# Staging the eight early adapter-delta groups in idle `h_ring` slots instead of the two-slot `stage` buffer

A Trainium2 kernel in raw Bass, reviewed for correctness before it was run.

## The reference

~~~python
import numpy as np
import jax
import jax.numpy as jnp
def _softmax(x, axis=-1):
    return jax.nn.softmax(x, axis=axis)
def _gelu(x):
    return jax.nn.gelu(x, approximate=True)
def _silu(x):
    return jax.nn.silu(x)
def _sigmoid(x):
    return jax.nn.sigmoid(x)
def _layernorm(x, axis=-1, eps=1e-05):
    m = jnp.mean(x, axis=axis, keepdims=True)
    v = jnp.var(x, axis=axis, keepdims=True)
    return (x - m) / jnp.sqrt(v + eps)
def _scatter_add(tgt, idx, src, axis=0):
    return tgt.at[idx].add(src)
def _segment_sum(src, seg, n):
    return jax.ops.segment_sum(src, seg, n)
kernel_name = 'mk_cond_seq_d2_seqx_r2_f8a922'
def setup_inputs(seed: int=0):
    np.random.seed(seed)
    _w = jnp.asarray
    def _rec_inputs():
        import jax
        import jax.numpy as jnp
        _rk = jax.random.key(seed)
        x = -0.0003929 + 0.9999 * jax.random.normal(jax.random.fold_in(_rk, 1), (2, 2048, 512), jnp.float32)
        _lenS = 2048 - jax.random.randint(jax.random.fold_in(_rk, 7), (2,), 0, max(1, 2048 // 4) + 1, jnp.int32)
        _lenS2 = 2048 - jax.random.randint(jax.random.fold_in(_rk, 8), (2,), 0, max(1, 2048 // 4) + 1, jnp.int32)
        cond_256 = -0.0209273 + 1.04763 * jax.random.normal(jax.random.fold_in(_rk, 11), (2, 128), jnp.float32)
        return (x, cond_256)
    x, cond_256 = _rec_inputs()
    def _L0_cond_setup():
        import jax, jax.numpy as jnp
        import numpy as np
        EPS = 1e-06
        def act_quant(x):
            scale = 127.0 / jnp.clip(jnp.max(jnp.abs(x), axis=-1, keepdims=True), 1e-05, None)
            return jnp.clip(jnp.round(x * scale), -128.0, 127.0) / scale
        def weight_quant(w):
            scale = 1.0 / jnp.clip(jnp.mean(jnp.abs(w)), 1e-05, None)
            return jnp.clip(jnp.round(w * scale), -1.0, 1.0) / scale
        key = jax.random.key(seed)
        k0, k1, k2, k3, k4 = jax.random.split(key, 5)
        B, S, D, FF, C = (4, 2048, 512, 2048, 128)
        return {'x': jax.random.normal(k0, (B, S, D), jnp.float32), 'cond': jax.random.normal(k1, (B, C), jnp.float32), 'norm_w': jax.random.normal(k2, (D, C), jnp.float32) * 0.02, 'up_w': jax.random.normal(k3, (2 * FF, D), jnp.float32) * 0.02, 'down_w': jax.random.normal(k4, (D, FF), jnp.float32) * 0.02}
    _L0_cond_all = _L0_cond_setup()
    _L0_cond_in = {k: v for k, v in _L0_cond_all.items() if k in ('norm_w', 'up_w', 'down_w')}
    del _L0_cond_all
    def _L1_cond_setup():
        import jax, jax.numpy as jnp
        import numpy as np
        DIM = 512
        BN = 128
        H = 128
        DELTA_SCALE = 0.1
        key = jax.random.key(seed)
        ks = jax.random.split(key, 10)
        B, L = (16, 1024)
        def init(k, shape, fan_in):
            bound = 1.0 / np.sqrt(fan_in)
            return jax.random.uniform(k, shape, jnp.float32, -bound, bound)
        return {'x': jax.random.normal(ks[0], (B, L, DIM), jnp.float32), 'h_lang': jax.random.normal(ks[1], (B, H), jnp.float32), 'Wd': init(ks[2], (BN, DIM), DIM), 'bd': init(ks[3], (BN,), DIM), 'Wu': init(ks[4], (DIM, BN), BN), 'bu': init(ks[5], (DIM,), BN), 'Wdd': init(ks[6], (BN * DIM, H), H), 'bdd': init(ks[7], (BN * DIM,), H), 'Wdu': init(ks[8], (DIM * BN, H), H), 'bdu': init(ks[9], (DIM * BN,), H)}
    _L1_cond_all = _L1_cond_setup()
    _L1_cond_in = {k: v for k, v in _L1_cond_all.items() if k in ('Wd', 'bd', 'Wu', 'bu', 'Wdd', 'bdd', 'Wdu', 'bdu')}
    del _L1_cond_all
    return {'x': x, 'cond_256': cond_256, 'L0_cond_norm_w': _L0_cond_in['norm_w'], 'L0_cond_up_w': _L0_cond_in['up_w'], 'L0_cond_down_w': _L0_cond_in['down_w'], 'L1_cond_Wd': _L1_cond_in['Wd'], 'L1_cond_bd': _L1_cond_in['bd'], 'L1_cond_Wu': _L1_cond_in['Wu'], 'L1_cond_bu': _L1_cond_in['bu'], 'L1_cond_Wdd': _L1_cond_in['Wdd'], 'L1_cond_bdd': _L1_cond_in['bdd'], 'L1_cond_Wdu': _L1_cond_in['Wdu'], 'L1_cond_bdu': _L1_cond_in['bdu']}
def reference(x, cond_256, L0_cond_norm_w, L0_cond_up_w, L0_cond_down_w, L1_cond_Wd, L1_cond_bd, L1_cond_Wu, L1_cond_bu, L1_cond_Wdd, L1_cond_bdd, L1_cond_Wdu, L1_cond_bdu):
    import jax
    import jax.numpy as jnp
    def _L0_cond_ref(x, cond, norm_w, up_w, down_w):
        import jax, jax.numpy as jnp
        import numpy as np
        EPS = 1e-06
        def act_quant(x):
            scale = 127.0 / jnp.clip(jnp.max(jnp.abs(x), axis=-1, keepdims=True), 1e-05, None)
            return jnp.clip(jnp.round(x * scale), -128.0, 127.0) / scale
        def weight_quant(w):
            scale = 1.0 / jnp.clip(jnp.mean(jnp.abs(w)), 1e-05, None)
            return jnp.clip(jnp.round(w * scale), -1.0, 1.0) / scale
        scale = cond @ norm_w.T + 1.0
        ms = jnp.mean(x * x, axis=-1, keepdims=True)
        h = x * (scale[:, None, :] * jax.lax.rsqrt(ms + EPS))
        u = h @ up_w.T
        val, gate = jnp.split(u, 2, axis=-1)
        h = val * jax.nn.gelu(gate, approximate=False)
        hq = h + jax.lax.stop_gradient(act_quant(h) - h)
        wq = down_w + jax.lax.stop_gradient(weight_quant(down_w) - down_w)
        y = hq @ wq.T
        return y + x
    def _L1_cond_ref(x, h_lang, Wd, bd, Wu, bu, Wdd, bdd, Wdu, bdu):
        import jax, jax.numpy as jnp
        import numpy as np
        DIM = 512
        BN = 128
        H = 128
        DELTA_SCALE = 0.1
        B, L, D = x.shape
        dWd = ((h_lang @ Wdd.T + bdd) * DELTA_SCALE).reshape(B, BN, D)
        dWu = ((h_lang @ Wdu.T + bdu) * DELTA_SCALE).reshape(B, D, BN)
        Wd_b = Wd + dWd
        Wu_b = Wu + dWu
        down = jax.nn.relu(jnp.einsum('bld,bnd->bln', x, Wd_b) + bd)
        up = jnp.einsum('bln,bdn->bld', down, Wu_b) + bu
        return x + up
    x = _L0_cond_ref(x, cond_256, L0_cond_norm_w, L0_cond_up_w, L0_cond_down_w)
    x = _L1_cond_ref(x, cond_256, L1_cond_Wd, L1_cond_bd, L1_cond_Wu, L1_cond_bu, L1_cond_Wdd, L1_cond_bdd, L1_cond_Wdu, L1_cond_bdu)
    return x
_drawn_inputs = setup_inputs
def setup_inputs(seed=0):
    import zlib
    import numpy as np
    out = dict(_drawn_inputs(seed))
    spreads = {}
    factors = {'L1_cond_bd': 5.074}
    for name, (base, spread) in spreads.items():
        noise = np.random.default_rng([zlib.crc32(name.encode()), seed]).standard_normal(out[name].shape)
        drawn = base * np.exp(spread * noise) if base else spread * noise
        out[name] = jnp.asarray(drawn.astype(out[name].dtype))
    for name, factor in factors.items():
        out[name] = (out[name] * factor).astype(out[name].dtype)
    return out
~~~

## The kernel before

This version passed the check below.

Parts that the change does not touch are left out, as marked.

~~~python
from contextlib import ExitStack
import numpy as np
import concourse.bass as bass
from concourse import mybir
from concourse.alu_op_type import AluOpType as ALU
F32 = mybir.dt.float32
F16 = mybir.dt.float16
F8 = mybir.dt.float8e4
I32 = mybir.dt.int32
ACT = mybir.ActivationFunctionType
AX_X = mybir.AxisListType.X
AR = bass.bass_isa.ReduceOp
P = 128
B, S, D = 2, 2048, 512
FF = 2048
H = 128
BN = 128
TB = 512
NT = TB // P
NB = B * S // TB
KD = D // P
NP = FF // P
UW = 2 * P
TS = 2 * TB
NSB = NB // 2
NQ = NSB * NP
EPS_RMS = 1e-6
EPS_QUANT = 1e-5
DELTA_SCALE = 0.1
Q_UNIT = 2.0 ** -24
W_UNIT = 2.0 ** -9
EXP_MASK = 0x7F800000
RSQRT_SEED = 0x5F3759DF
NEWTON = 3
U_EXP, X_EXP = 14, 8
NG_HALF = BN * D // (4 * 512)
NG = 2 * NG_HALF
B11, T1, T2, B21, T3, B22, T4 = range(7)
MOVING = {1: B11, 5: T1, 6: T2, 2: B21, 7: T3, 3: B22, 4: T4}
# ... lines 40 to 47 left out
ORDER, PACKED = slot_tables()
SLOTS = NP + 5
U_SLOT = (16, 17, 18, 20)
SUM_SLOT = 19
EARLY = 8
EARLY_SLOT = {**{n: 8 + n for n in range(4, 8)}, **{n: n - 8 for n in range(12, 16)}}
DW_QUADS = ((1, EARLY), (NP, 26), (43, NG))
# ... lines 55 to 63 left out
ASSEMBLE = 45
QUANTISE = {3: 2, 4: 2, 5: 2, 6: 2, 7: 2, 8: 2, 9: 2, 10: 1}
Y_FIRST = 10
DOWN_QUANTISE = (0, 3, 4, 5, 6, 7, 8, 9)
SQUARES = {4: (0, 0), 5: (0, 2), 7: (1, 0), 8: (1, 2)}
STAT = {6: 0, 9: 1}
ROOTS = 10
SPREAD = {11: 0, 12: 1}
NEXT_X = {2: 0, 5: 1}
MID_AT = {49: 0, 52: 1, 55: 2}
UP_AT = {n + 1 + k // 2: (i, (k, k + 1)) for n, i in MID_AT.items() for k in (0, 2)}
ADAPTERS = (0, 1, 2, 3, 4, 5, 7, 6)
def side_work(n):
    s, j = divmod(n, NP)
    work = [("dw", g) for g in groups_of_quad(n)]
    if n + 2 < NP:
        work.append(("bounds", n))
# ... lines 81 to 96 left out
def aux_plan():
# ... lines 98 to 101 left out
    uses = [("scale", 0), ("stat", 0), ("turn", 0), ("bounds", -2)]
    uses += [("dw", g) for g in range(5)] + [("bounds", -1)]
    uses += [("dw", g) for g in range(5, EARLY)]
    for n in range(NQ):
        uses += side_work(n)
    uses += mid(3) + mid(4) + up(3) + up(4) + mid(5) + up(5) + mid(7) + up(7) + mid(6) + up(6)
    return {key: n for n, key in enumerate(uses)}
def build(nc, x, cond, norm_w, up_w, down_w, Wd, bd, Wu, bu, Wdd, bdd, Wdu, bdu, out):
    aux = aux_plan()
    aux_keys = list(aux)
    with ExitStack() as ctx:
        def sb(name, shape, dt=F32):
            return ctx.enter_context(nc.sbuf_tensor(name, shape, dt))
        def sem(name):
            return ctx.enter_context(nc.semaphore(name))
        ue_dram = nc.dram_tensor("ue_dram", [NP, P, 2 * 768], F16, kind="Internal").ap()
        ul_dram = nc.dram_tensor("ul_dram", [NP, P, 2 * 1024], F16, kind="Internal").ap()
        u_e = sb("u_e", [P, 2, 2, 768], F16)
        u_l = sb("u_l", [P, 2, 2, 1024], F16)
        t_mov = sb("t_mov", [P, 7, 2, 2 * TB], F16)
        h_ring = sb("h_ring", [P, SLOTS, TS])
        x_sb = sb("x_sb", [P, 2, KD, TB])
        res = sb("res", [P, 4, TB])
# ... lines 125 to 129 left out
        v_sb = sb("v_sb", [P, TB])
        stage = sb("stage", [P, 2, TB])
        l1_wd = sb("l1_wd", [P, B, KD, BN])
        l1_wu = sb("l1_wu", [P, B, D])
# ... lines 134 to 154 left out
        d_raw = res[:, 0:2, :].rearrange("p a t -> p (a t)")
        norm_raw = stage[:, 0, :]
        h_half = h_ring[:, :, :].rearrange("p s t -> p (s t)").bitcast(F16).rearrange(
            "p (s t) -> p s t", s=SLOTS)
        a_ps = [ctx.enter_context(nc.psum_tensor(f"a_ps{n}", [P, TB], F32)) for n in range(2)]
        b_ps = [ctx.enter_context(nc.psum_tensor(f"b_ps{n}", [P, TB], F32)) for n in range(2)]
        c_ps = ctx.enter_context(nc.psum_tensor("c_ps", [P, TB], F32))
        e_ps = ctx.enter_context(nc.psum_tensor("e_ps", [P, TB], F32))
        aux_ps = [ctx.enter_context(nc.psum_tensor(f"aux_ps{n}", [P, TB], F32)) for n in range(2)]
        def bank(*key):
            return aux_ps[aux[key] % 2]
        spread_first = [b_ps[1], c_ps]
        def u_raw(j):
            return h_ring[:, U_SLOT[j % 4], :].rearrange("p (k m) -> p k m", k=KD)
        def s_sum(j, first, last):
            total = yscale[:, :] if j % 2 else h_ring[:, SUM_SLOT, :]
            return total[:, 256 * first:256 * last]
        def x_half(t, half):
            return x_sb[:, t, 2 * half:2 * half + 2, :].rearrange("p k t -> p (k t)")
        def t_slot(s, n):
            return h_ring[:, ORDER[s][n] if s else 8 + n, :]
        def t_sum(s, m):
            return {B11: x_half(0, 0), T1: t_slot(s, 0), T2: t_slot(s, 1), B21: x_half(0, 1),
                    T3: t_slot(s, 3), B22: x_half(1, 1), T4: t_slot(s, 2)}[m]
        def t_args(s, m):
            b12 = x_half(1, 0)
            a, b = {T1: (b12, t_sum(s, B11)), T2: (t_sum(s, B22), t_sum(s, T1)),
                    T3: (t_sum(s, B22), b12), T4: (t_sum(s, B21), t_sum(s, T2))}[m]
            return t_sum(s, m), a, b, ALU.subtract
        def h_slot(n):
            s, j = divmod(n, NP)
            return h_ring[:, ORDER[s][j], :]
        def q_slot(s, c):
            return h_half[:, PACKED[s][c // 2], TS * (c % 2):TS * (c % 2) + TS]
        def last_q(t, c):
            m = NP * t + c
            if m < 28:
                flat = t_mov[:, :, :, :].rearrange("p m a t -> p (m a t)")
            else:
                m, flat = m - 28, u_l[:, :, :, :].rearrange("p b a m -> p (b a m)")
            return flat[:, TB * m:TB * m + TB]
        def x_block(dram, i):
            return dram[:, :, TB * i:TB * i + TB]
        def w_tile(n):
            if n in EARLY_SLOT:
                return h_ring[:, EARLY_SLOT[n], :]
            return w_ring[:, n % 4, :]
        def ad_slot(i):
            return w_ring[:, 2 * (i % 2):2 * (i % 2) + 2, :].rearrange(
                "p a t -> p (a t)").rearrange("p (k t) -> p k t", k=KD)
        def x1_block(i):
            return x_sb[:, i % 2, :, :] if i >= NB - 2 else ad_slot(i)
        s_small = sem("s_small")
        s_bias = sem("s_bias")
        s_u = [sem(f"s_u{n}") for n in range(4)]
        s_d = sem("s_d")
        s_w = [sem(f"s_w{n}") for n in range(4)]
        s_w_early = {n: sem(f"s_w_early{n}") for n in EARLY_SLOT}
        s_x0 = [sem(f"s_load_first{k}") for k in range(2 * KD)]
        s_x = [sem(f"s_load_x{t}") for t in range(2)]
        s_move = [sem(f"s_move{n}") for n in range(2)]
        s_e_put = [sem(f"s_e_put{n}") for n in range(2)]
        s_l_put = [sem(f"s_l_put{n}") for n in range(2)]
        s_e_load = [sem(f"s_e_load{n}") for n in range(2)]
        s_l_load = [sem(f"s_l_load{n}") for n in range(2)]
        s_res = [sem(f"s_res{n}") for n in range(2)]
        s_res_put = [sem(f"s_res_put{n}") for n in range(2)]
        s_ad = [sem(f"s_ad{n}") for n in range(2)]
        s_ad_put = [sem(f"s_ad_put{n}") for n in range(2)]
        s_last_store = sem("s_last_store")
        s_zero = sem("s_zero")
        s_const = sem("s_const")
        s_table = sem("s_table")
        s_p = {m: sem(f"s_p{m}") for m in range(1, 8)}
        s_seed_b = sem("s_seed_b")
        s_seed_c = sem("s_seed_c")
        s_p5sb = sem("s_p5sb")
        s_v = sem("s_v")
        s_g1 = sem("s_g1")
        s_g2 = sem("s_g2")
        s_h1 = sem("s_h1")
        s_h2 = sem("s_h2")
        s_abs1 = sem("s_abs1")
        s_abs2 = sem("s_abs2")
        s_max1 = sem("s_max1")
        s_max2 = sem("s_max2")
        s_ma = [sem(f"s_ma{t}") for t in range(2)]
        s_aux = sem("s_aux")
        s_down = [sem(f"s_down{t}") for t in range(2)]
        s_um = sem("s_um")
# ... lines 245 to 268 left out
        s_dsum = sem("s_dsum")
        s_stat1 = sem("s_stat1")
        s_pow0 = sem("s_pow0")
        s_wq = sem("s_wq")
# ... lines 273 to 278 left out
        def bank_free(key):
            kind, i = key[:2]
            at = ADAPTERS.index(i) if kind in ("mid", "up") else 0
            return {
# ... lines 283 to 287 left out
                "mean": (s_mean, 1),
                "dw": (s_stage, i + 1),
                "y": (s_x1, KD * i + key[-1] + 1),
                "mid": (s_relu, at + 1),
# ... lines 292 to 295 left out
        def _(sp):
# ... lines 297 to 313 left out
                sp.wait_ge(s_e_put[j % 2], 16 * (NP // 2))
                sp.dma_start(u_e[:, n % 2, :, :].rearrange("p a m -> p (a m)"), ue_dram[j])\
                    .then_inc(s_e_load[n % 2], 16)
            def load_l(n):
                j = n % NP
                sp.wait_ge(s_p[4], n - 1)
                sp.wait_ge(s_l_put[j % 2], 16 * (NP // 2))
                sp.dma_start(u_l[:, n % 2, :, :].rearrange("p a m -> p (a m)"), ul_dram[j])\
                    .then_inc(s_l_load[n % 2], 16)
            def load_d(n):
                if 1 <= n < 9:
                    sp.wait_ge(s_dabs, n)
                elif n >= 9:
                    sp.wait_ge(s_wq, n - 8)
                sp.dma_start(d_raw, down_w[n % 8]).then_inc(s_d, 16)
            def load_w(n):
                src = Wdd if n < NG else Wdu
                if n in EARLY_SLOT:
                    if n >= 12:
                        sp.wait_ge(s_stat1, KD)
                    sp.dma_start(w_tile(n), src[n]).then_inc(s_w_early[n], 16)
                    return
                if n >= 20:
                    sp.wait_ge(s_aux, aux["dw", (n - 4) // 2] + 1)
                elif n >= 8:
                    sp.wait_ge(s_aux, aux["dw", (n - 8) // 2] + 1)
                sp.dma_start(w_tile(n), src[n % NG]).then_inc(s_w[n % 4], 16)
            def load_res(m):
                if m < 2:
                    sp.wait_ge(s_wq, 8)
                else:
                    sp.wait_ge(s_res_put[m % 2], 16 * (m // 2))
                i, k = divmod(m, KD)
                sp.dma_start(res[:, m % 2, :], x_block(x, i)[:, k, :]).then_inc(s_res[m % 2], 16)
            def put_res(m):
                i, k = divmod(m, KD)
                sp.wait_ge(s_x1, m + 1)
                sp.dma_start(x_block(out, i)[:, k, :], res[:, m % 2, :])\
                    .then_inc(s_res_put[m % 2], 16)
            def move(g):
                sp.wait_ge(s_stage, g + 1)
                for b in range(B):
                    rows = stage[b:b + 97:32, g % 2, :]
                    if g < NG_HALF:
                        dst = l1_wd[g:g + 97:32, b, :, :].rearrange("q k n -> q (k n)")
                    else:
                        dst = l1_wu[g - NG_HALF:g - NG_HALF + 97:32, b, :]
                    sp.dma_start(dst, rows).then_inc(s_move[g % 2], 16)
            def load_ad(i):
                if i < 2:
                    sp.wait_ge(s_l1w, 4)
                else:
                    sp.wait_ge(s_ad_put[i % 2], 16 * (i // 2))
                for k in range(2):
                    sp.wait_ge(s_res_put[k], 16 * 2 * (i + 1))
                sp.dma_start(ad_slot(i), x_block(out, i)).then_inc(s_ad[i % 2], 16)
            def put_ad(i):
                sp.wait_ge(s_out, KD * (i + 1))
                sp.dma_start(x_block(out, i), ad_slot(i)).then_inc(s_ad_put[i % 2], 16)
            def load_x(s, t):
                sp.wait_ge(s_tlo, 7 * s)
                i = 2 * s + t if s < NSB else NB - 2 + t
                sp.dma_start(x_sb[:, t, :, :], x_block(x, i)).then_inc(s_x[t], 16)
            for k in range(KD):
                sp.dma_start(x_sb[:, 0, k, :], x_block(x, 0)[:, k, :]).then_inc(s_x0[k], 16)
            load_u(0)
            for k in range(KD):
                sp.dma_start(x_sb[:, 1, k, :], x_block(x, 1)[:, k, :]).then_inc(s_x0[KD + k], 16)
            load_u(1)
            for n in range(4):
                load_w(n)
            load_u(2)
            for n in range(4, 8):
                load_w(n)
            load_u(3)
            sp.dma_start(bd_sb, bd).then_inc(s_bias, 16)
            sp.dma_start(bu_sb[:, :], bu).then_inc(s_bias, 16)
            put_e(0)
            for n in range(12, 16):
                load_w(n)
            load_w(8)
            load_w(9)
            move(0)
            load_w(10)
            load_w(11)
# ... lines 399 to 405 left out
            for n in range(NQ):
# ... lines 407 to 444 left out
                if n == ASSEMBLE - 1:
                    for n2, parts in ((2 * NG, (Wd, bdd)), (2 * NG + 1, (Wu, bdu))):
                        sp.wait_ge(s_aux, aux["dw", (n2 - 4) // 2] + 1)
                        for c, part in enumerate(parts):
                            sp.dma_start(w_ring[:, n2 % 4, 512 * c:512 * c + 512], part)\
# ... lines 450 to 475 left out
        def _(pool):
# ... lines 477 to 479 left out
            pool.affine_select(out=ident[:, :], in_=ident[:, :], compare_op=ALU.is_equal, fill=0.0,
                               base=0, pattern=[[-1, P]], channel_multiplier=1).then_inc(s_const, 1)
            def a_block(j, half, which):
                return u_raw(j)[:, 2 * half:2 * half + 2, P * which:P * which + P]
            def weight_sums(j):
                pool.wait_ge(s_u[j % 4], 16 * (j // 4 + 1))
# ... lines 486 to 517 left out
        def _(act):
            def first_squares(t):
                for k in range(KD):
                    act.wait_ge(s_x0[KD * t + k], 16)
                    act.activation(h_ring[:, KD * t + k, 0:TB], x_sb[:, t, k, :], ACT.Square)\
                        .then_inc(s_sq, 1)
            def square(i, k):
# ... lines 525 to 537 left out
            def u_high(j, part):
# ... lines 539 to 556 left out
                else:
                    act.wait_ge(s_us, 4 * j + 4)
                    dst = u_l[:, buf, hi, 512:1024]
                    src = s_sum(j, 2, 4)
                act.activation(dst, src, ACT.Copy, scale=um_mul[:, j:j + 1]).then_inc(s_uhi, 1)
            def t_high(s, m):
                if s:
# ... lines 564 to 568 left out
                else:
                    act.wait_ge(s_t[m], s + 1)
                act.activation(t_mov[:, m, 0, :], t_sum(s, m), ACT.Copy).then_inc(s_thi, 1)
            def seed_b(n):
                act.wait_ge(s_p[1], n + 1)
                if n >= 2:
                    act.wait_ge(s_h1, n - 1)
                act.activation(b_ps[n % 2][:, :], a_ps[n % 2][:, :], ACT.Copy)\
                    .then_inc(s_seed_b, 1)
            def keep_p5(n):
                act.wait_ge(s_p[5], n + 1)
                if n >= 1:
                    act.wait_ge(s_v, n)
                act.activation(p5_sb[:, :], e_ps[:, :], ACT.Copy).then_inc(s_p5sb, 1)
            def gate1(n):
                s, j = divmod(n, NP)
                act.wait_ge(s_p[2], n + 1)
                if s == 0:
                    act.wait_ge(s_umul, 3 * (j + 1))
                if n >= 1:
                    act.wait_ge(s_max1, n)
                act.activation(gelu1[:, :], a_ps[n % 2][:, :], ACT.Gelu,
                               scale=unscale[:, s // 2, j:j + 1]).then_inc(s_g1, 1)
            def gate2(n):
                s, j = divmod(n, NP)
                act.wait_ge(s_p[3], n + 1)
                if n >= 1:
                    act.wait_ge(s_max2, n)
                act.activation(gelu2[:, :], c_ps[:, :], ACT.Gelu,
                               scale=unscale[:, s // 2, j:j + 1]).then_inc(s_g2, 1)
            def absolute1(n):
                act.wait_ge(s_h1, n + 1)
                act.activation(gelu1[:, :], h_slot(n)[:, 0:TB], ACT.Abs).then_inc(s_abs1, 1)
            def absolute2(n):
                act.wait_ge(s_h2, n + 1)
                act.activation(gelu2[:, :], h_slot(n)[:, TB:TS], ACT.Abs).then_inc(s_abs2, 1)
            def down_abs(n):
                act.wait_ge(s_d, 16 * (n + 1))
                act.activation(d_raw, d_raw, ACT.Abs, accum_out=dabs[:, n:n + 1])\
                    .then_inc(s_dabs, 1)
            def stage_group(g):
                aux_ready(act, "dw", g)
                if g >= 2:
                    act.wait_ge(s_move[g % 2], 16 * B * (g // 2))
                act.activation(stage[:, g % 2, :], bank("dw", g)[:, :], ACT.Copy)\
                    .then_inc(s_stage, 1)
            def adapter_relu(i):
                at = ADAPTERS.index(i)
                aux_ready(act, "mid", i)
                if at >= 2:
                    aux_ready(act, "up", ADAPTERS[at - 2], KD - 1)
                act.wait_ge(s_bias, 32)
                act.activation(stage[:, at % 2, :], bank("mid", i)[:, :], ACT.Relu,
                               bias=bd_sb[:, 0:1]).then_inc(s_relu, 1)
            act.dma_start(norm_raw, norm_w).then_inc(s_small, 16)
            act.wait_ge(s_zero, 1)
            act.dma_start(cond_sb[:, 0:B], cond).then_inc(s_small, 16)
            act.wait_ge(s_const, 1)
            act.activation(ms_half[:, 0:1], ones[:, 0:1], ACT.Gelu).then_inc(s_table, 1)
            first_squares(0)
            row_sums(0)
            first_squares(1)
            row_sums(1)
            u_high(0, 0)
            u_high(0, 1)
            t_high(0, B11)
            u_high(0, 2)
            u_high(0, 3)
            seed_b(0)
            stage_group(0)
            row_sums(2)
            stage_group(1)
            stage_group(2)
            t_high(0, T1)
            stage_group(3)
            t_high(0, T2)
            keep_p5(0)
            t_high(0, B21)
            stage_group(4)
            for n in range(NQ):
                s, j = divmod(n, NP)
                last = j == NP - 1 and s + 1 < NSB
                if n == 0:
                    t_high(0, T3)
                    stage_group(5)
                else:
                    seed_b(n)
                if last:
                    t_high(s + 1, B11)
                if n and j == 0:
                    t_high(s, T3)
                if j in SQUARES and s + 1 < NSB:
                    square(2 * s + 2 + SQUARES[j][0], SQUARES[j][1])
                if n:
                    keep_p5(n)
                if last:
                    t_high(s + 1, T1)
                if s == 0 and j + 1 < NP:
                    u_high(j + 1, 0)
                if n:
                    gate2(n - 1)
                if s == 0 and j + 1 < NP:
                    u_high(j + 1, 1)
                if j == 0:
                    t_high(s, B22)
                if n:
                    absolute2(n - 1)
                if last:
                    t_high(s + 1, T2)
                if s == 0 and j + 3 < NP:
                    row_sums(j + 3)
                if n:
                    absolute1(n - 1)
                if j == 0:
                    t_high(s, T4)
                if s == 0 and j + 1 < NP:
                    u_high(j + 1, 2)
                    u_high(j + 1, 3)
                gate1(n)
                if last:
                    t_high(s + 1, B21)
                if s == 0 and 4 <= j < 12:
                    down_abs(j - 4)
                if j in SQUARES and s + 1 < NSB:
                    square(2 * s + 2 + SQUARES[j][0], SQUARES[j][1] + 1)
                if n == 0:
                    stage_group(6)
                    stage_group(7)
                for g in groups_of_quad(n):
                    stage_group(g)
                if n in MID_AT:
                    adapter_relu(MID_AT[n])
            gate2(NQ - 1)
            absolute2(NQ - 1)
            absolute1(NQ - 1)
            for i in ADAPTERS[3:]:
                adapter_relu(i)
        @block.tensor
        def _(pe):
            def take(*key):
                n = aux[key]
                if n >= 2:
                    pe.wait_ge(*bank_free(aux_keys[n - 2]))
                return aux_ps[n % 2]
            def weight(n, p, part, k):
                e, l = u_e[:, n % 2, part, :], u_l[:, n % 2, part, :]
                col = P * k
                return {1: e[:, col:col + P], 5: e[:, 256 + col:256 + col + P],
                        6: e[:, 512 + col:512 + col + P],
                        4: l[:, 2 * col:2 * col + P], 2: l[:, 2 * col + P:2 * col + 2 * P],
                        7: l[:, 512 + col:512 + col + P],
                        3: l[:, 768 + col:768 + col + P]}[p]
            def product(n, p):
                s, j = divmod(n, NP)
                if s == 0:
                    pe.wait_ge(s_ulo, 4 * j + {1: 1, 5: 2, 6: 2, 2: 3, 4: 3, 7: 4, 3: 4}[p])
                elif p in (1, 5, 6):
                    pe.wait_ge(s_e_load[n % 2], 16 * ((n - NP) // 2 + 1))
                else:
                    pe.wait_ge(s_l_load[n % 2], 16 * ((n - NP) // 2 + 1))
                if j == 0:
                    pe.wait_ge(s_tlo, 7 * s + MOVING[p] + 1)
                if p == 1:
                    if n >= 2:
                        pe.wait_ge(s_g1, n - 1)
                    ps = a_ps[n % 2]
                elif p == 5:
                    if n >= 1:
                        pe.wait_ge(s_p5sb, n)
                    ps = e_ps
# ... lines 739 to 764 left out
            def adapter_group(g):
                ps = take("dw", g)
                for q in range(4):
                    n = 2 * g + q // 2
# ... lines 769 to 777 left out
            def stat(i):
                ps = take("stat", i)
                if i == 0:
                    pe.wait_ge(s_sqr, KD - 1)
                    sq = h_ring[:, 0, 0:TB]
                else:
                    pe.wait_ge(s_sqp, (KD - 1) * (i - 1))
# ... lines 785 to 789 left out
            def stat1(k):
                pe.wait_ge(s_sq, KD + k + 1)
                for t in range(NT):
                    mm = pe.matmul(e_ps[:, NT * k + t:NT * k + t + 1],
                                   h_ring[:, KD + k, P * t:P * t + P], ones[:, 0:1],
                                   start=True, stop=True)
                mm.then_inc(s_stat1, 1)
            def spread_rs(i):
                ps = spread_first[i] if i < 2 else take("rs", i)
# ... lines 799 to 865 left out
            def adapter_up(i, k):
# ... lines 867 to 869 left out
                pe.matmul(ps[:, :], l1_wu[:, i // 4, P * k:P * k + P],
                          stage[:, ADAPTERS.index(i) % 2, :],
                          start=True, stop=True).then_inc(s_aux, 1)
            def adapter_ups(i, ks):
# ... lines 874 to 899 left out
            for n in range(NQ):
# ... lines 901 to 923 left out
                for key in side_work(n):
                    if key[0] == "dw":
                        adapter_group(key[1])
                    elif key[0] == "stat":
# ... lines 928 to 973 left out
        def _(dve):
# ... lines 975 to 979 left out
            def power(j):
                key, count = (("turn", 0), 3) if j == 0 else (("bounds", j - 3), 1)
                aux_ready(dve, *key)
                top, bits = um_top[0:1, 0:count], um_top[0:1, 0:count].bitcast(I32)
                row = bank(*key)[0:1, 0:P * count].rearrange("p (n m) -> p n m", n=count)
                if j == 1:
                    dve.wait_ge(s_pow0, 1)
# ... lines 987 to 1021 left out
            def condition():
                aux_ready(dve, "scale", 0)
                dve.tensor_scalar(cs[:, :, :].rearrange("p k b -> p (k b)"),
                                  bank("scale", 0)[:, 0:KD * B], 1.0, None, ALU.add)\
                    .then_inc(s_cs, 1)
                dve.wait_ge(s_cs, 1)
# ... lines 1028 to 1042 left out
            def first_sum_squares():
                total = h_ring[:, 0, 0:TB]
                for k in range(1, KD):
                    dve.wait_ge(s_sq, k + 1)
                    if k > 1:
                        dve.wait_ge(s_sqr, k - 1)
                    dve.tensor_tensor(total, total, h_ring[:, k, 0:TB], ALU.add)\
                        .then_inc(s_sqr, 1)
            def mean_square(i):
                col = NT * (i % 2)
                if i == 1:
                    dve.wait_ge(s_stat1, KD)
                    total = ms_half[:, col:col + NT]
                    link(dve.tensor_reduce(
                        total, e_ps[:, 0:KD * NT].rearrange("p (k t) -> p t k", k=KD), AX_X,
                        ALU.add))
                else:
                    aux_ready(dve, "stat", i)
                    total = bank("stat", i)[:, 0:NT]
                dve.tensor_scalar(ms[:, col:col + NT], total, 1.0 / D, EPS_RMS,
                                  ALU.mult, ALU.add).then_inc(s_ms, 1)
            def rsqrt(i, count=1):
# ... lines 1065 to 1067 left out
                if i == 0:
                    dve.wait_ge(s_table, 1)
                a, half, t = ms[:, cols], ms_half[:, cols], rs_t[:, cols]
                y = rs[:, s % 2, cols]
                link(dve.tensor_scalar(half, a, -0.5, None, ALU.mult))
                link(dve.tensor_scalar(t.bitcast(I32), a.bitcast(I32), 1, None,
                                       ALU.logical_shift_right))
                link(dve.tensor_scalar(y.bitcast(I32), t.bitcast(I32), -1.0, float(RSQRT_SEED),
                                       ALU.mult, ALU.add))
                for n in range(NEWTON):
                    link(dve.tensor_tensor(t, y, y, ALU.mult))
                    link(dve.tensor_tensor(t, t, half, ALU.mult))
                    ins = dve.scalar_tensor_tensor(out=y, in0=t, scalar=1.5, in1=y,
                                                   op0=ALU.add, op1=ALU.mult)
# ... lines 1082 to 1084 left out
            def x_scaled(i, ks=range(KD)):
# ... lines 1086 to 1088 left out
                else:
                    aux_ready(dve, "rs", i)
                    roots = bank("rs", i)
                b = i // 4
                for k in ks:
                    xk = x_sb[:, i % 2, k, :]
                    dve.scalar_tensor_tensor(out=xk, in0=roots[:, :],
                                             scalar=cs_x[:, k, b:b + 1], in1=xk,
                                             op0=ALU.mult, op1=ALU.mult).then_inc(s_xs, 1)
            def moving_sum(s, m):
                if s == 0:
                    dve.wait_ge(s_xs, {T1: 4, T2: 6, T3: 6, T4: 8}[m])
                else:
                    dve.wait_ge(s_xs, 2 * KD * (s + 1))
                    if s == 1:
                        dve.wait_ge(s_ulo, 4 * NP - 4)
                    else:
                        aux_ready(dve, "y", 2 * s - 3, KD - 1)
                for part in {T2: (T1,), T4: (T2,)}.get(m, ()):
                    dve.wait_ge(s_t[part], s + 1)
                dve.tensor_tensor(*t_args(s, m)).then_inc(s_t[m], 1)
            def add_squares(i, k):
                dve.wait_ge(s_sq, KD * i + k + 1)
                if k > 1:
                    dve.wait_ge(s_sqp, (KD - 1) * (i - 2) + k - 1)
                dve.tensor_tensor(res[:, 2, :], res[:, 2, :], res[:, 3, :], ALU.add)\
                    .then_inc(s_sqp, 1)
            def t_low(s, m):
                dve.wait_ge(s_thi, 7 * s + m + 1)
                dve.tensor_tensor(t_mov[:, m, 1, :], t_sum(s, m), t_mov[:, m, 0, :],
                                  ALU.subtract)\
                    .then_inc(s_tlo, 1)
            def seed_c(n):
                dve.wait_ge(s_p[6], n + 1)
                dve.wait_ge(s_p5sb, n + 1)
                if n:
                    dve.wait_ge(s_g2, n)
                dve.tensor_tensor(c_ps[:, :], b_ps[n % 2][:, :], p5_sb[:, :], ALU.add)\
                    .then_inc(s_seed_c, 1)
            def val2(n):
                dve.wait_ge(s_p[7], n + 1)
                if n:
                    dve.wait_ge(s_h2, n)
                dve.tensor_tensor(v_sb[:, :], b_ps[n % 2][:, :], p5_sb[:, :], ALU.add)\
                    .then_inc(s_v, 1)
            def slot_empty(n):
                s, j = divmod(n, NP)
                if s == 0:
                    if j == 0:
                        dve.wait_ge(s_stat1, KD)
                    return
                if n == NP:
                    dve.wait_ge(s_ulo, 4 * NP)
                if 4 <= j <= 11:
                    dve.wait_ge(s_q, NP * (s - 1) + 2 * (j - 4) + 2)
                elif j == 12:
                    dve.wait_ge(s_q, NP * s - 1)
                elif j == 13:
                    aux_ready(dve, "y", 2 * s - 1, KD - 1)
            def multiply2(n):
                s, j = divmod(n, NP)
                dve.wait_ge(s_v, n + 1)
                dve.wait_ge(s_g2, n + 1)
                slot_empty(n)
                dve.scalar_tensor_tensor(out=h_slot(n)[:, TB:TS], in0=v_sb[:, :],
                                         scalar=unscale[:, s // 2, j:j + 1], in1=gelu2[:, :],
                                         op0=ALU.mult, op1=ALU.mult).then_inc(s_h2, 1)
            def multiply1(n):
                s, j = divmod(n, NP)
                dve.wait_ge(s_p[4], n + 1)
                dve.wait_ge(s_g1, n + 1)
                dve.scalar_tensor_tensor(out=h_slot(n)[:, 0:TB], in0=b_ps[n % 2][:, :],
                                         scalar=unscale[:, s // 2, j:j + 1], in1=gelu1[:, :],
                                         op0=ALU.mult, op1=ALU.mult).then_inc(s_h1, 1)
            def running_max(n, total, absolute, ready, done):
                s, j = divmod(n, NP)
                dve.wait_ge(ready, n + 1)
                if j == 0:
                    if s:
                        for t in range(2):
                            dve.wait_ge(s_ma[t], s)
                    dve.tensor_scalar(total, absolute, 0.0, None, ALU.max).then_inc(done, 1)
                else:
                    dve.wait_ge(done, n)
                    dve.tensor_tensor(total, absolute, total, ALU.max).then_inc(done, 1)
            def running_max1(n):
                running_max(n, hmax[:, 0:TB], gelu1[:, :], s_abs1, s_max1)
            def running_max2(n):
                running_max(n, hmax[:, TB:TS], gelu2[:, :], s_abs2, s_max2)
            def step(cols):
                link(dve.tensor_scalar(yscale[:, cols], yscale[:, cols], EPS_QUANT,
                                       1.0 / (127.0 * Q_UNIT), ALU.max, ALU.mult))
# ... lines 1181 to 1185 left out
            def scales(s, t):
                half = slice(TB * t, TB * t + TB)
                dve.wait_ge(s_ma[t], s)
                step(half)
                inverse(half)
                y_scale(half)
            def quantise(s, cs_):
                for c in cs_:
# ... lines 1194 to 1206 left out
            def residual(i, ks):
                s, t = divmod(i, 2)
                for k in ks:
                    m = KD * i + k
                    if i < NB - 2:
                        aux_ready(dve, "y", i, k)
                        y, xk = bank("y", i, k)[:, :], res[:, k % 2, :]
                        dve.wait_ge(s_res[k % 2], 16 * (2 * i + k // 2 + 1))
                    else:
# ... lines 1216 to 1223 left out
            def finish(i, k):
                aux_ready(dve, "up", i, k)
                dve.wait_ge(s_bias, 32)
                xk = x1_block(i)[:, k, :]
                dve.scalar_tensor_tensor(out=xk, in0=bank("up", i, k)[:, :],
                                         scalar=bu_sb[:, k:k + 1], in1=xk,
                                         op0=ALU.add, op1=ALU.add).then_inc(s_out, 1)
# ... lines 1231 to 1233 left out
            def down_scale():
                aux_ready(dve, "mean", 0)
                ins = dve.tensor_scalar(wmean[:, :], bank("mean", 0)[:, 0:1],
                                        1.0 / (D * FF * W_UNIT), 1e-5 / W_UNIT, ALU.mult, ALU.max)
                ins.then_inc(s_mean, 1)
# ... lines 1239 to 1245 left out
            def assemble(n, b):
                dve.wait_ge(s_move[n], 16 * B * NG // 2)
                dve.wait_ge(s_move[1 - n], 16 * B * NG // 2)
                dst = (l1_wd[:, b, :, :].rearrange("p k n -> p (k n)"), l1_wu[:, b, :])[n]
                slot = (2 * NG + n) % 4
# ... lines 1251 to 1282 left out
            for n in range(NQ):
# ... lines 1284 to 1311 left out
                if s == 0:
                    if j + 1 < NP:
                        u_scale(j + 1, bank("bounds", j - 1)[:, P:P + 1])
                    if j + 2 < NP:
                        power(j + 2)
# ... lines 1317 to 1401 left out
def kernel(x, cond_256, L0_cond_norm_w, L0_cond_up_w, L0_cond_down_w, L1_cond_Wd, L1_cond_bd,
# ... lines 1403 to 1426 left out
    for name, a in lay.items():
        a = np.ascontiguousarray(a)
        arrays[f"in_{name}"] = a
        args.append(nc.dram_tensor(f"in_{name}", a.shape, mybir.dt.from_np(a.dtype),
                                   kind="ExternalInput").ap())
    args.append(nc.dram_tensor("out", (P, KD, B * S), F32, kind="ExternalOutput").ap())
# ... lines 1433 to 1436 left out
~~~

## The change

The first eight delta groups were copied from PSUM into the two-slot `stage` buffer, so ScalarE had to wait for the move DMAs before staging the next group. This version gives groups 0 to 7 their own halves of `h_ring` slots 0 to 3, which are idle until quad 0 to 3 write their hidden values. ScalarE then no longer waits for the moves early on, and groups 6 and 7 are staged sooner within quad 0, which frees the auxiliary PSUM banks earlier. VectorE takes over the guard: before writing slot j it waits for the moves of groups 2j and 2j+1.

~~~diff
--- before.py
+++ after.py
@@ -198,8 +198,12 @@
         def w_tile(n):
             if n in EARLY_SLOT:
                 return h_ring[:, EARLY_SLOT[n], :]
             return w_ring[:, n % 4, :]
+        def group_rows(g):
+            if g < EARLY:
+                return h_ring[:, g // 2, TB * (g % 2):TB * (g % 2) + TB]
+            return stage[:, g % 2, :]
         def ad_slot(i):
             return w_ring[:, 2 * (i % 2):2 * (i % 2) + 2, :].rearrange(
                 "p a t -> p (a t)").rearrange("p (k t) -> p k t", k=KD)
         def x1_block(i):
@@ -352,9 +356,9 @@
                     .then_inc(s_res_put[m % 2], 16)
             def move(g):
                 sp.wait_ge(s_stage, g + 1)
                 for b in range(B):
-                    rows = stage[b:b + 97:32, g % 2, :]
+                    rows = group_rows(g)[b:b + 97:32, :]
                     if g < NG_HALF:
                         dst = l1_wd[g:g + 97:32, b, :, :].rearrange("q k n -> q (k n)")
                     else:
                         dst = l1_wu[g - NG_HALF:g - NG_HALF + 97:32, b, :]
@@ -607,11 +611,11 @@
                 act.activation(d_raw, d_raw, ACT.Abs, accum_out=dabs[:, n:n + 1])\
                     .then_inc(s_dabs, 1)
             def stage_group(g):
                 aux_ready(act, "dw", g)
-                if g >= 2:
+                if g >= EARLY + 2:
                     act.wait_ge(s_move[g % 2], 16 * B * (g // 2))
-                act.activation(stage[:, g % 2, :], bank("dw", g)[:, :], ACT.Copy)\
+                act.activation(group_rows(g), bank("dw", g)[:, :], ACT.Copy)\
                     .then_inc(s_stage, 1)
             def adapter_relu(i):
                 at = ADAPTERS.index(i)
                 aux_ready(act, "mid", i)
@@ -668,16 +672,20 @@
                 if n:
                     gate2(n - 1)
                 if s == 0 and j + 1 < NP:
                     u_high(j + 1, 1)
+                if n == 0:
+                    stage_group(6)
                 if j == 0:
                     t_high(s, B22)
                 if n:
                     absolute2(n - 1)
                 if last:
                     t_high(s + 1, T2)
                 if s == 0 and j + 3 < NP:
                     row_sums(j + 3)
+                if n == 0:
+                    stage_group(7)
                 if n:
                     absolute1(n - 1)
                 if j == 0:
                     t_high(s, T4)
@@ -690,11 +698,8 @@
                 if s == 0 and 4 <= j < 12:
                     down_abs(j - 4)
                 if j in SQUARES and s + 1 < NSB:
                     square(2 * s + 2 + SQUARES[j][0], SQUARES[j][1] + 1)
-                if n == 0:
-                    stage_group(6)
-                    stage_group(7)
                 for g in groups_of_quad(n):
                     stage_group(g)
                 if n in MID_AT:
                     adapter_relu(MID_AT[n])
@@ -1133,10 +1138,11 @@
                     .then_inc(s_v, 1)
             def slot_empty(n):
                 s, j = divmod(n, NP)
                 if s == 0:
-                    if j == 0:
-                        dve.wait_ge(s_stat1, KD)
+                    if 2 * j < EARLY:
+                        for half in range(2):
+                            dve.wait_ge(s_move[half], 16 * B * (j + 1))
                     return
                 if n == NP:
                     dve.wait_ge(s_ulo, 4 * NP)
                 if 4 <= j <= 11:
~~~

## The check

The check is the build for the chip, then a run in the instruction-level simulator with its race detector on. The run must end, and the outputs must be finite and agree with the reference within bounds. The ways it can end:

A. it passes
B. a data race: two accesses to the same memory (SBUF, PSUM or DRAM) that nothing orders, a PSUM bank conflict among them
C. a semaphore race: a wait that different increments can meet, or an increment or clear that is not ordered with a wait and can change what the wait sees
D. deadlock or hang: instructions wait on each other for ever, whether the build finds the cycle, the simulator stops, or the run times out
E. NaN or inf turns up in an output or on the way
F. wrong values: finite, but they differ from the reference by more than the check allows
G. a read of memory that was never written or still holds another tile's data, or an access out of bounds
H. the build refuses the kernel: no space, an operand or instruction that the hardware rules do not allow, or a check of the builder such as low-precision accumulation
I. the chip stops the program with an error

## The review, before the run

**New buffer, first use.** Groups 0..7 map to `h_ring[:, g // 2, TB * (g % 2):...]`, slots 0..3.
- Earlier users of those slots are the first squares. ScalarE writes them, VectorE sums them under `s_sqr`, and PE `stat(0)` reads slot 0.
- `stat(0)` waits `s_sqr` 3 and precedes every `dw` in `aux_plan`. `aux_ready(act, "dw", g)` therefore orders all of that before the staging copy. Safe.
- Tiles 4..7 and 12..15 sit in slots 12..15 and 4..7, the quad-0 T sums in 8..11, and U in 16, 17, 18 and 20. No overlap.

**New buffer, reuse.** `multiply2(j)` and then `multiply1(j)` write slot j, assuming `ORDER[0]` is the identity. `slot_empty` sits in `multiply2` only. That covers both halves, because `multiply2(j)` comes first on VectorE.

**Dropped `s_stat1` wait.** `mean_square(1)` already makes VectorE wait for `s_stat1`. The slot 4..7 readers on PE precede the products that `multiply2(4)` depends on. Safe.

**`s_move` counts.** Each `move(g)` issues two DMAs of +16 on `s_move[g % 2]`. Groups 0, 2, 4, 6 bring `s_move[0]` to 32, 64, 96, 128, and the odd groups do the same on `s_move[1]`. `16 * B * (j + 1)` is arithmetically the right total for groups 2j and 2j+1.

**`s_move` identity of increments (least trusted).** A total is proof only if no later move on that semaphore can already be in flight before the counted ones have landed.
- Before, `stage_group(2)` waited `s_move[0] >= 32`, so `move(2)`, which waits `s_stage >= 3`, could not be issued until `move(0)` had landed. The same held for every later pair.
- The new test `if g >= EARLY + 2` removes that wait for groups 2 to 9.
- `move(0)`, `move(2)` and `move(4)` are now ordered only by `s_stage`, which says nothing about DMA completion. All three can be in flight on `s_move[0]`.
- `multiply2(0)` then waits `s_move[0] >= 32`. One DMA of `move(0)` plus one of `move(2)` meets it while the other row of `move(0)` is still being read.
- On the chip it is worse. The Trainium skill's "DMA: Bandwidth & Descriptors" says an HWDGE DMA on k engines gets 16−k counted at once. These four-row transfers have k at most 4, so each adds at least 12 immediately, and three DMAs exceed 32 with nothing landed. The same page asks for one semaphore per in-flight slot.
- No other visible wait separates the moves. Later `s_move` readers are `stage_group(10+)` and `assemble`.
- The j = 1, 2, 3 waits (64, 96, 128) share the ambiguity. For j = 3, `move(8)` may also be outstanding.
- The rest of the kernel avoids this pattern: `s_x0` has eight semaphores, `s_w_early` one per tile, and `s_w` reuse is gated by `s_aux`.

**Later `s_move` waits.** `stage_group(10)` waits 160, the sum of moves 0, 2, 4, 6, 8, and `move(10)` cannot be issued before it. Unambiguous. Groups 8 and 9 are the first staging in `stage` after `norm_raw`, whose reader is ordered through `s_aux`.

**Deadlock from the new VectorE waits.** In the old order moves 0..5 were complete before ScalarE reached `gate2(0)`, and move 7 before `stage_group(9)`, around quad 2. None depended on the `multiply2` that now waits for it.

**Deadlock from moving groups 6 and 7.** `stage_group(6)` now precedes `t_high(0, B22)`.
- PE's `take("dw", 6)` needs the `("bounds", -1)` bank, read by `u_scale(1)` and `power(2)`. `u_high(1, 0)` already needed `u_scale(1)` before B22, so that path holds.
- It would hang if PE issued group 6 after product 3, or group 7 after product 4. That order is in omitted lines; the placement suggests the groups lie before those products.

**Shapes and numerics.** `group_rows(g)[b:b+97:32, :]` is four rows of 512 fp32, as before. Values are unchanged.

Chances: A 0.12, B 0.13, C 0.61, D 0.09, E 0.01, F 0.02, G 0.01, H 0.01, I 0.00

Forecast: C

## The result

The version failed with a semaphore race.

~~~text
SemaphoreRace: DVE (I-8119) waits for semaphore $129 s_move0 >= 32, which can be met by SP (I-89) (incremented it to 16), SP (I-90) (incremented it to 32) and also by SP (I-118) (incremented it to 112), SP (I-119) (incremented it to 128): on hardware the wait may pass after either.
~~~

## The repair

A later version passed the same check. Against the failing version:

~~~diff
--- before.py
+++ after.py
@@ -211,18 +211,19 @@
         s_small = sem("s_small")
         s_bias = sem("s_bias")
         s_u = [sem(f"s_u{n}") for n in range(4)]
         s_d = sem("s_d")
         s_w = [sem(f"s_w{n}") for n in range(4)]
         s_w_early = {n: sem(f"s_w_early{n}") for n in EARLY_SLOT}
         s_x0 = [sem(f"s_load_first{k}") for k in range(2 * KD)]
         s_x = [sem(f"s_load_x{t}") for t in range(2)]
         s_move = [sem(f"s_move{n}") for n in range(2)]
+        s_move_early = [sem(f"s_move_early{n}") for n in range(EARLY // 2)]
         s_e_put = [sem(f"s_e_put{n}") for n in range(2)]
         s_l_put = [sem(f"s_l_put{n}") for n in range(2)]
         s_e_load = [sem(f"s_e_load{n}") for n in range(2)]
         s_l_load = [sem(f"s_l_load{n}") for n in range(2)]
         s_res = [sem(f"s_res{n}") for n in range(2)]
         s_res_put = [sem(f"s_res_put{n}") for n in range(2)]
         s_ad = [sem(f"s_ad{n}") for n in range(2)]
         s_ad_put = [sem(f"s_ad_put{n}") for n in range(2)]
         s_last_store = sem("s_last_store")
@@ -356,19 +357,20 @@
                     .then_inc(s_res_put[m % 2], 16)
             def move(g):
                 sp.wait_ge(s_stage, g + 1)
                 for b in range(B):
                     rows = group_rows(g)[b:b + 97:32, :]
                     if g < NG_HALF:
                         dst = l1_wd[g:g + 97:32, b, :, :].rearrange("q k n -> q (k n)")
                     else:
                         dst = l1_wu[g - NG_HALF:g - NG_HALF + 97:32, b, :]
-                    sp.dma_start(dst, rows).then_inc(s_move[g % 2], 16)
+                    moved = s_move_early[g // 2] if g < EARLY else s_move[g % 2]
+                    sp.dma_start(dst, rows).then_inc(moved, 16)
             def load_ad(i):
                 if i < 2:
                     sp.wait_ge(s_l1w, 4)
                 else:
                     sp.wait_ge(s_ad_put[i % 2], 16 * (i // 2))
                 for k in range(2):
                     sp.wait_ge(s_res_put[k], 16 * 2 * (i + 1))
                 sp.dma_start(ad_slot(i), x_block(out, i)).then_inc(s_ad[i % 2], 16)
             def put_ad(i):
@@ -607,19 +609,19 @@
                 act.wait_ge(s_h2, n + 1)
                 act.activation(gelu2[:, :], h_slot(n)[:, TB:TS], ACT.Abs).then_inc(s_abs2, 1)
             def down_abs(n):
                 act.wait_ge(s_d, 16 * (n + 1))
                 act.activation(d_raw, d_raw, ACT.Abs, accum_out=dabs[:, n:n + 1])\
                     .then_inc(s_dabs, 1)
             def stage_group(g):
                 aux_ready(act, "dw", g)
                 if g >= EARLY + 2:
-                    act.wait_ge(s_move[g % 2], 16 * B * (g // 2))
+                    act.wait_ge(s_move[g % 2], 16 * B * ((g - EARLY) // 2))
                 act.activation(group_rows(g), bank("dw", g)[:, :], ACT.Copy)\
                     .then_inc(s_stage, 1)
             def adapter_relu(i):
                 at = ADAPTERS.index(i)
                 aux_ready(act, "mid", i)
                 if at >= 2:
                     aux_ready(act, "up", ADAPTERS[at - 2], KD - 1)
                 act.wait_ge(s_bias, 32)
                 act.activation(stage[:, at % 2, :], bank("mid", i)[:, :], ACT.Relu,
@@ -1134,20 +1136,19 @@
                 dve.wait_ge(s_p[7], n + 1)
                 if n:
                     dve.wait_ge(s_h2, n)
                 dve.tensor_tensor(v_sb[:, :], b_ps[n % 2][:, :], p5_sb[:, :], ALU.add)\
                     .then_inc(s_v, 1)
             def slot_empty(n):
                 s, j = divmod(n, NP)
                 if s == 0:
                     if 2 * j < EARLY:
-                        for half in range(2):
-                            dve.wait_ge(s_move[half], 16 * B * (j + 1))
+                        dve.wait_ge(s_move_early[j], 16 * B * 2)
                     return
                 if n == NP:
                     dve.wait_ge(s_ulo, 4 * NP)
                 if 4 <= j <= 11:
                     dve.wait_ge(s_q, NP * (s - 1) + 2 * (j - 4) + 2)
                 elif j == 12:
                     dve.wait_ge(s_q, NP * s - 1)
                 elif j == 13:
                     aux_ready(dve, "y", 2 * s - 1, KD - 1)
@@ -1244,20 +1245,22 @@
                 ins.then_inc(s_mean, 1)
                 dve.wait_ge(s_mean, 1)
                 link(dve.reciprocal(wmul[:, :], wmean[:, :]))
             def down_quantise(n):
                 dve.wait_ge(s_d, 16 * (8 + n + 1))
                 link(dve.tensor_scalar(d_raw, d_raw, wmul[:, 0:1], W_UNIT, ALU.mult, ALU.min))
                 dve.tensor_scalar(wq[:, 2 * n:2 * n + 2, :].rearrange("p c d -> p (c d)"), d_raw,
                                   -W_UNIT, None, ALU.max, saturate=False).then_inc(s_wq, 1)
             def assemble(n, b):
-                dve.wait_ge(s_move[n], 16 * B * NG // 2)
-                dve.wait_ge(s_move[1 - n], 16 * B * NG // 2)
+                for moved in s_move_early:
+                    dve.wait_ge(moved, 16 * B * 2)
+                for moved in s_move:
+                    dve.wait_ge(moved, 16 * B * (NG - EARLY) // 2)
                 dst = (l1_wd[:, b, :, :].rearrange("p k n -> p (k n)"), l1_wu[:, b, :])[n]
                 slot = (2 * NG + n) % 4
                 dve.wait_ge(s_w[slot], 16 * (ring_use(2 * NG - 1) + 2))
                 link(dve.tensor_tensor(dst, dst, w_ring[:, slot, 512:1024], ALU.add))
                 dve.scalar_tensor_tensor(out=dst, in0=dst, scalar=DELTA_SCALE,
                                          in1=w_ring[:, slot, 0:512],
                                          op0=ALU.mult, op1=ALU.add).then_inc(s_l1w, 1)
             last_banks = [[b_ps[0], b_ps[1], a_ps[0], a_ps[1]], [a_ps[0], a_ps[1], e_ps, c_ps]]
             dve.memset(cond_sb[:, :], 0.0).then_inc(s_zero, 1)
~~~

## Which parts matter

Each of these was run through the same check:

- only the part of the repair at lines 220 to 220 (from `s_e_put = [sem(f"s_e_put{n}") for n in range(2)]`) of the failing version: failed with a semaphore race, as before
- only the part of the repair at lines 616 to 616 (from `act.wait_ge(s_move[g % 2], 16 * B * (g // 2))`) of the failing version: failed with a semaphore race, as before
- the repair without its part at lines 365 to 365 (from `sp.dma_start(dst, rows).then_inc(s_move[g % 2], 16)`) of the failing version: deadlocked ("DeadlockException: Deadlock detected! / simulate(): machine quiescent with 23 timeline(s) still parked — deadlock: /   core 0 I-1141: parked on SemWait { wait: SyncWait { sync_type: semaphore, id: 184, ant_name: Some("s_ulo"), wait_mode: sem_ge_imm, wait_value: Some(12), wait_reg: None }, receive_overhead_ns: 35 }")
- the repair without its part at lines 616 to 616 (from `act.wait_ge(s_move[g % 2], 16 * B * (g // 2))`) of the failing version: deadlocked ("DeadlockException: Deadlock detected! / simulate(): machine quiescent with 16 timeline(s) still parked — deadlock: /   core 0 I-1173: parked on SemWait { wait: SyncWait { sync_type: semaphore, id: 184, ant_name: Some("s_ulo"), wait_mode: sem_ge_imm, wait_value: Some(28), wait_reg: None }, receive_overhead_ns: 35 }")
- the repair without its part at lines 1143 to 1144 (from `for half in range(2):`) of the failing version: deadlocked ("DeadlockException: Deadlock detected! / simulate(): machine quiescent with 22 timeline(s) still parked — deadlock: /   core 0 I-1141: parked on SemWait { wait: SyncWait { sync_type: semaphore, id: 184, ant_name: Some("s_ulo"), wait_mode: sem_ge_imm, wait_value: Some(12), wait_reg: None }, receive_overhead_ns: 35 }")
- the repair without its part at lines 1253 to 1254 (from `dve.wait_ge(s_move[n], 16 * B * NG // 2)`) of the failing version: deadlocked ("DeadlockException: Deadlock detected! / simulate(): machine quiescent with 42 timeline(s) still parked — deadlock: /   core 0 I-1245: parked on SemWait { wait: SyncWait { sync_type: semaphore, id: 207, ant_name: Some("s_x1"), wait_mode: sem_ge_imm, wait_value: Some(16), wait_reg: None }, receive_overhead_ns: 8 }")

## Why

**The fault.** `move(g)` issues two DMAs, each with `.then_inc(s_move[g % 2], 16)`. The even moves 0, 2, 4, 6 therefore raise `s_move[0]` to 32, 64, 96 and 128.

Before the change, `stage_group(g)` waited `act.wait_ge(s_move[g % 2], 16 * B * (g // 2))` for every g from 2 on. `move(g)` needs `s_stage` at g + 1, so it could not start until the previous move on the same semaphore had landed.

The change replaces `if g >= 2:` with `if g >= EARLY + 2:`, because each early group now has its own rows. The data hazard that this wait guarded is gone, but the wait also kept the moves apart on the shared semaphore. `s_stage` says only that the source was written, not that an earlier move finished.

In the same change, `slot_empty` starts to count on that semaphore: `dve.wait_ge(s_move[half], 16 * B * (j + 1))`. For j = 0 and half = 0 this is 16 · 2 · 1 = 32, the wait in the message.

`multiply2(0)` reaches it only after `s_g2` is 1. On ScalarE, `gate2(0)` stands in trip n = 1, while groups 6 and 7 are staged in trip n = 0. So `move(6)` may already be in flight.

The message fits this count. I-89 and I-90 bring the semaphore to 16 and 32, the two DMAs of `move(0)`. I-118 and I-119 bring it to 112 and 128, the seventh and eighth increments, which are `move(6)` if the moves are issued in group order. Nothing orders the second pair after the first, so a count of 32 does not prove that `move(0)` has read its rows.

**The repair.** `s_move_early[g // 2]` gives groups 2j and 2j + 1 a semaphore of their own, and `slot_empty` waits `dve.wait_ge(s_move_early[j], 16 * B * 2)`. That is 64, the sum of the only four increments the semaphore ever gets. The wait can be met only when all four DMAs are complete, so this is a cure and does not merely quiet the checker.

The parts run as follows.
- The declaration alone, or the changed `stage_group` threshold alone, still races.
- Without the new increment target in `move`, the kernel deadlocks. Nothing raises `s_move_early`, so the first such wait on VectorE can never be met.
- Without the `slot_empty` part it also deadlocks. ScalarE's `absolute2(0)` waits for `multiply2(0)`, which waits for `s_move[0]` at 32. That semaphore now starts with `move(8)`, which needs `stage_group(8)`. This closes if group 8 is staged after `absolute2(0)`, as `DW_QUADS` suggests; `groups_of_quad` is in lines left out.
- Without the new threshold, `stage_group(10)` waits for 160 when only `move(8)`'s 32 can have arrived, because `move(10)` needs that staging first.
- Without the new totals, `assemble` waits for 1024 when only 28 moves, or 896, ever reach each `s_move`.

The last two parts keep the counts in step with the split; they do not remove the race themselves.

The early staging in `h_ring`, the relaxed condition `if g >= EARLY + 2:`, the earlier calls for groups 6 and 7 and the dropped `s_stat1` wait all remain in the passing version. They need no change once the semaphores are split.

**Not settled.** By that count the message names only moves 0 and 6. By the printed code moves 2 and 4 look equally unordered, and why they are not listed is not shown. The later waits at j = 1 to 3 have the same form, but no message names them.

## On a chip

It could do harm: the skill page on DMA says that in-flight DMAs sharing a semaphore can fill each other's count, and that an HWDGE DMA on k engines adds 16 − k at once. With four-row transfers k is at most 4, so three DMAs can pass 32 with nothing landed, and `multiply2(0)` and `multiply1(0)`, which write the two halves of the slot, could overwrite rows still being moved into the adapter weights. Whether the timing on a chip would ever allow it is not shown, since quad 0's products and gates come first.

## The review in hindsight

The review chose the right letter and the right wait. The deciding step was to ask what else the removed wait had ordered: "A total is proof only if no later move on that semaphore can already be in flight before the counted ones have landed." It then set `s_move` at 32 against several moves gated only by `s_stage`.

One small gap: it listed "`move(0)`, `move(2)` and `move(4)`" as in flight together and paired `move(0)` with `move(2)`. The tool paired the increments to 16 and 32 with those to 112 and 128, which by count are `move(6)`. The ScalarE order shows that `move(6)` belongs on the list: `stage_group(6)` is in trip n = 0, and `gate2(0)`, which `multiply2(0)` waits for, is in trip n = 1.

## What to carry to other kernels

When a change gives each item its own buffer and drops the reuse wait, check whether that wait also kept DMAs on a shared semaphore one at a time. A partial total on a DMA semaphore proves an earlier transfer only if no later one on it can be in flight before the counted ones have landed; otherwise keep the transfers on it one at a time, or give each slot its own semaphore and wait for its full sum. After splitting a semaphore, recompute every other wait on the old one: here each wait left at its old total deadlocked.
